# A change to a kernel

A Trainium2 kernel in Tile for eight cores. Each change is traced through the code before it is run; then its result is given, and at the end why.

## The inputs

From the reference program:

~~~python
kernel_name = 'mk_seq_postln_d1_jaxref_r4_5ff5ba'
~~~

The reference program's inputs, by name, type and shape, before any split over the cores:

~~~text
L0_attn_x: bfloat16 [4, 1024, 512]
L0_attn_wq: bfloat16 [512, 512]
L0_attn_bq: bfloat16 [512]
L0_attn_wk: bfloat16 [512, 512]
L0_attn_bk: bfloat16 [512]
L0_attn_wv: bfloat16 [512, 512]
L0_attn_bv: bfloat16 [512]
L0_attn_wo: bfloat16 [512, 512]
L0_attn_bo: bfloat16 [512]
L0_ffn_gate_w: bfloat16 [8, 512]
L0_ffn_w_gate: bfloat16 [8, 256, 512]
L0_ffn_w_up: bfloat16 [8, 256, 512]
L0_ffn_w_down: bfloat16 [8, 512, 256]
L0_ffn_sh_gate: bfloat16 [512, 512]
L0_ffn_sh_up: bfloat16 [512, 512]
L0_ffn_sh_down: bfloat16 [512, 512]
L0_ffn_se_gate_w: bfloat16 [1, 512]
~~~

## The kernel

This version passes the check below.

~~~python
import struct
import concourse.bass as bass
import concourse.tile as tile
from concourse import mybir
from concourse.kernels.custom_comms.mesh import tile_mesh_allgather_device, tile_mesh_alltoall_device
BF = mybir.dt.bfloat16
F32 = mybir.dt.float32
ACT = mybir.ActivationFunctionType
OP = mybir.AluOpType
AX = mybir.AxisListType
S_C = 3.2
SHIFT0 = 10.0
SAFE_LO, SAFE_HI = 1e-30, 1e30
MINUS1X2 = struct.unpack("<f", b"\x80\xbf\x80\xbf")[0]
def input_shard_spec():
    return {
        "L0_attn_x": (("core_a", "core_b"), None, None),
        "L0_attn_wq": ("hbm", None),
        "L0_attn_wk": ("hbm", None),
        "L0_attn_wv": ("hbm", None),
        "L0_attn_bq": ("hbm",),
    }
def kernel(tc, ins, outs):
    nc = tc.nc
    out = outs[0]
    x = ins["L0_attn_x"][0]
    pid = nc.partition_id()
    half = pid % 2
    peer = pid // 2 * 2 + (1 - half)
    with (
        tc.sbuf_pool(name="w", bufs=1) as wp,
        tc.sbuf_pool(name="a", bufs=1) as ap_,
        tc.sbuf_pool(name="wk", bufs=2) as wk,
        tc.psum_pool(name="ps", bufs=2) as psS,
        tc.psum_pool(name="pm", bufs=2) as psM,
        tc.psum_pool(name="pv", bufs=1) as psV,
    ):
        with tc.block(name="main", schedule_with_timeline_sim=True):
            def mm():
                return psM.tile([128, 512], F32, name="mm", tag="mm")
            def loadT(name, src2d, k, rows):
                t = wp.tile([128, k, rows], BF, name=name)
                nc.sync.dma_start_transpose(out=t[:], in_=src2d)
                return t
            xT = ap_.tile([128, 4, 1024], BF, name="xT")
            x_own = x[bass.ds(half * 512, 512), :]
            x_oth = x[bass.ds((1 - half) * 512, 512), :]
            wqT = loadT("wqT", ins["L0_attn_wq"][:, :], 4, 256)
            nc.sync.dma_start_transpose(out=xT[:, :, 0:512], in_=x_oth)
            wkT = loadT("wkT", ins["L0_attn_wk"][:, :], 4, 256)
            nc.sync.dma_start_transpose(out=xT[:, :, 512:1024], in_=x_own)
            wvT = loadT("wvT", ins["L0_attn_wv"][:, :], 4, 256)
            woT = wp.tile([128, 4, 512], BF, name="woT")
            wo = ins["L0_attn_wo"]
            nc.sync.dma_start_transpose(out=woT[:, 0:2, :], in_=wo[:, bass.ds(half * 256, 256)])
            nc.sync.dma_start_transpose(out=woT[:, 2:4, :], in_=wo[:, bass.ds((1 - half) * 256, 256)])
            shgT = loadT("shgT", ins["L0_ffn_sh_gate"][:, :], 4, 512)
            shuT = loadT("shuT", ins["L0_ffn_sh_up"][:, :], 4, 512)
            shdT = loadT("shdT", ins["L0_ffn_sh_down"][:, :], 4, 512)
            wgT = loadT("wgT", ins["L0_ffn_w_gate"][:, :, :].flatten_outer_dims(), 4, 2048)
            wuT = loadT("wuT", ins["L0_ffn_w_up"][:, :, :].flatten_outer_dims(), 4, 2048)
            wdT = loadT("wdT", ins["L0_ffn_w_down"][:, :, :].flatten_outer_dims(), 2, 4096)
            bqT = wp.tile([128, 2], BF, name="bqT")
            bvT = wp.tile([128, 4], BF, name="bvT")
            bv = ins["L0_attn_bv"]
            with nc.allow_non_contiguous_dma(reason="bias vectors"):
                nc.gpsimd.dma_start(out=bqT[:], in_=ins["L0_attn_bq"][:].rearrange("(j p) -> p j", p=128))
                for i, h0 in ((0, half), (2, 1 - half)):
                    nc.gpsimd.dma_start(out=bvT[:, i:i + 2],
                                        in_=bv[bass.ds(h0 * 256, 256)].rearrange("(j p) -> p j", p=128))
            bo = wp.tile([1, 512], BF, name="bo")
            nc.gpsimd.dma_start(out=bo[:], in_=ins["L0_attn_bo"][:].rearrange("(o c) -> o c", o=1))
            g9 = wp.tile([9, 512], BF, name="g9")
            nc.gpsimd.dma_start(out=g9[0:8, :], in_=ins["L0_ffn_gate_w"][:, :])
            nc.gpsimd.dma_start(out=g9[8:9, :], in_=ins["L0_ffn_se_gate_w"][:, :])
            xres = ap_.tile([128, 4, 512], BF, name="xres")
            nc.sync.dma_start(out=xres[:], in_=x_own.rearrange("(j p) c -> p j c", p=128))
            wz = wp.tile([128, 512], BF, name="wz")
            nc.vector.memset(wz[:], 0.0)
            pw = mm()
            for _ in range(16):
                nc.tensor.matmul(pw[:], lhsT=wz[:, 0:128], rhs=wz[:], start=True, stop=True)
            QA = ap_.tile([128, 2, 1024], BF, name="QA")
            QB = ap_.tile([128, 2, 1024], BF, name="QB")
            KA = ap_.tile([128, 2, 1024], BF, name="KA")
            KB = ap_.tile([128, 2, 1024], BF, name="KB")
            V = ap_.tile([128, 8, 8, 33], BF, name="V")
            warm = wp.tile([128, 1], F32, name="warm")
            nc.vector.memset(warm[:], 0.0)
            nc.scalar.activation(out=warm[:], in_=warm[:], func=ACT.Exp)
            mhalf = wp.tile([128, 1], F32, name="mhalf")
            nc.vector.memset(mhalf[:], -0.5)
            E = wp.tile([128, 128], BF, name="E")
            nc.vector.memset(E[:], 0.0)
            for src, dst in ((0, 32), (64, 96), (32, 0), (96, 64)):
                nc.vector.memset(E[src:src + 32, dst:dst + 1], S_C * S_C / 256.0)
            nc.vector.memset(V[:, :, :, 32:33], 1.0)
            for j0, j1 in ((0, 1), (1, 2)):
                for t, eng in ((KA, nc.vector), (KB, nc.gpsimd)):
                    for r in (32, 96):
                        eng.memset(t[r:r + 1, j0:j1, :].bitcast(F32), MINUS1X2)
            onesq = wp.tile([128, 128], BF, name="onesq")
            nc.vector.memset(onesq[:], 1.0)
            ones1 = wp.tile([1, 128], BF, name="ones1")
            nc.vector.memset(ones1[:], 1.0)
            identf = wp.tile([128, 128], F32, name="identf")
            ident = wp.tile([128, 128], BF, name="ident")
            nc.gpsimd.memset(identf[:], 0.0)
            nc.gpsimd.affine_select(out=identf[:], in_=identf[:], compare_op=OP.not_equal,
                                    fill=1.0, base=0, pattern=[[-1, 128]], channel_multiplier=1)
            nc.vector.tensor_copy(ident[:], identf[:])
            RS = 1.0 / 32.0 ** 0.5
            bqs = wp.tile([128, 2], F32, name="bqs")
            nc.vector.tensor_scalar(out=bqs[:], in0=bqT[:], scalar1=RS, scalar2=None, op0=OP.mult)
            ksum = ap_.tile([128, 4, 2], F32, name="ksum")
            kneg = ap_.tile([128, 4], F32, name="kneg")
            kss = ap_.tile([128, 4], F32, name="kss")
            Ejs, qsqs = {}, {}
            def k_proj(j):
                kr = wk.tile([128, 1024], BF, name="kraw")
                for hh in range(2):
                    p = mm()
                    for c in range(4):
                        nc.tensor.matmul(p[:], lhsT=wkT[:, c, j * 128:(j + 1) * 128],
                                         rhs=xT[:, c, hh * 512:(hh + 1) * 512],
                                         start=(c == 0), stop=(c == 3))
                    nc.scalar.activation(out=kr[:, hh * 512:(hh + 1) * 512], in_=p[:], func=ACT.Identity,
                                         accum_out=ksum[:, j, hh:hh + 1])
                nc.vector.tensor_scalar(out=kneg[:, j:j + 1], in0=ksum[:, j, 0:1], scalar1=ksum[:, j, 1:2],
                                        scalar2=-1.0 / 1024, op0=OP.add, op1=OP.mult)
                sqj = wk.tile([128, 256], BF, name="sqj")
                nc.scalar.activation(out=sqj[:], in_=kr[:, 0:256], func=ACT.Square,
                                     bias=kneg[:, j:j + 1], accum_out=kss[:, j:j + 1])
                Ej = wk.tile([128, 128], BF, name="Ej")
                nc.vector.tensor_scalar(out=Ej[:], in0=E[:], scalar1=kss[:, j:j + 1], scalar2=None, op0=OP.mult)
                for eng, dst, do, so in ((nc.vector, KA, 0, 0), (nc.vector, KA, 64, 64),
                                         (nc.vector, KB, 0, 32), (nc.vector, KB, 64, 96)):
                    eng.tensor_scalar(out=dst[do:do + 32, j, :], in0=kr[so:so + 32, :],
                                      scalar1=kneg[so:so + 32, j:j + 1], scalar2=None, op0=OP.add)
                Ejs[j] = Ej
            def k_shift(j, hh):
                p2 = mm()
                nc.tensor.matmul(p2[:], lhsT=Ejs[j][:], rhs=qsqs.pop((j, hh))[:], start=True, stop=True)
                sh = wk.tile([128, 512], F32, name="sh")
                nc.vector.tensor_scalar(out=sh[:].bitcast(mybir.dt.int32), in0=p2[:].bitcast(mybir.dt.int32),
                                        scalar1=0.5, scalar2=float(0x1FBD1DF5), op0=OP.mult, op1=OP.add)
                for dst, do, so in ((QA, 32, 32), (QA, 96, 96), (QB, 32, 0), (QB, 96, 64)):
                    nc.vector.tensor_scalar(out=dst[do:do + 1, j, hh * 512:(hh + 1) * 512], in0=sh[so:so + 1, :], scalar1=SHIFT0,
                                            scalar2=None, op0=OP.add)
            def q_proj(j, hh):
                p = mm()
                cols = slice(hh * 512, (hh + 1) * 512)
                for c in range(4):
                    nc.tensor.matmul(p[:], lhsT=wqT[:, c, j * 128:(j + 1) * 128], rhs=xT[:, c, cols],
                                     start=(c == 0), stop=(c == 3))
                qr = wk.tile([128, 512], BF, name="qraw", bufs=4)
                nc.scalar.activation(out=qr[:], in_=p[:], func=ACT.Identity, bias=bqs[:, j:j + 1], scale=RS)
                qsq = wk.tile([128, 512], BF, name="qsq", bufs=4)
                nc.vector.tensor_tensor(out=qsq[:], in0=qr[:], in1=qr[:], op=OP.mult)
                qsqs[j, hh] = qsq
                for dst, do, so in ((QA, 0, 0), (QA, 64, 64), (QB, 0, 32), (QB, 64, 96)):
                    nc.gpsimd.tensor_copy(dst[do:do + 32, j, cols], qr[so:so + 32, :])
            def v_proj(i, eng):
                p = mm()
                for k in range(2):
                    kt = 2 * i + k
                    for c in range(4):
                        nc.tensor.matmul(p[:, k * 256:(k + 1) * 256], lhsT=xT[:, c, kt * 128:(kt + 1) * 128],
                                         rhs=wvT[:, c, :], start=(c == 0 and k == 0), stop=(c == 3),
                                         skip_group_check=True)
                src_ = p[:].rearrange("p (k h d) -> p k h d", d=32, k=2)
                if eng == "act":
                    nc.scalar.copy(V[:, 2 * i:2 * i + 2, :, 0:32], src_)
                else:
                    nc.vector.tensor_copy(V[:, 2 * i:2 * i + 2, :, 0:32], src_)
            xresb = xres
            gT = wp.tile([128, 4, 9], BF, name="gT")
            def late_setup():
                p = mm()
                for c in range(4):
                    nc.tensor.matmul(p[:], lhsT=bvT[:, c:c + 1].to_broadcast([128, 128]), rhs=woT[:, c, :],
                                     start=(c == 0), stop=False)
                nc.tensor.matmul(p[:], lhsT=ones1[:], rhs=bo[:], start=False, stop=True)
                bob = ap_.tile([128, 512], F32, name="bob")
                nc.vector.tensor_copy(bob[:], p[:])
                for j in range(4):
                    nc.gpsimd.tensor_tensor(out=xresb[:, j, :], in0=xres[:, j, :], in1=bob[:], op=OP.add)
                pg = psM.tile([128, 4, 16], BF, name="pg", tag="mm")
                for c in range(4):
                    nc.tensor.transpose(pg[:, c, 0:9], g9[:, c * 128:(c + 1) * 128], ident[0:9, 0:9])
                nc.vector.tensor_copy(gT[:], pg[:, :, 0:9])
            of = out[:, :, :].flatten_outer_dims().rearrange("(r q p) c -> p q r c", q=4, p=128)
            ctxs = {}
            pending = []
            pvs = {}
            rcs = ap_.tile([128, 8, 8], F32, name="rcs")
            snd = [ap_.tile([128, 8, 256], BF, name="snd%d" % i) for i in range(2)]
            rcv = [ap_.tile([128, 8, 256], BF, name="rcv%d" % i) for i in range(2)]
            for t in snd:
                nc.gpsimd.memset(t[:].bitcast(F32), 0.0)
            for i, t in enumerate((woT, shgT, shuT, shdT, wgT, wuT, wdT)):
                nc.gpsimd.tensor_copy(rcv[0][:, 0, i:i + 1], t[:, 1, 0:1])
            def a_qk(pt, j, ab):
                QX, KX = ((QA, KA), (QB, KB))[ab]
                q0 = (pt % 2) * 512 + (pt // 2) * 128
                Ps = []
                for kh in range(2):
                    s = psS.tile([128, 2, 4, 128], F32, name="s", tag="s")
                    for k4 in range(4):
                        kt = kh * 4 + k4
                        for hd in range(2):
                            nc.tensor.matmul(
                                s[:, hd, k4, :],
                                lhsT=KX[64 * hd:64 * hd + 33, j, kt * 128:(kt + 1) * 128],
                                rhs=QX[64 * hd:64 * hd + 33, j, q0:q0 + 128],
                                start=True, stop=True)
                    P = wk.tile([128, 2, 4, 128], BF, name="P", bufs=6)
                    nc.scalar.activation(out=P[:], in_=s[:], func=ACT.Exp)
                    Ps.append(P)
                pending.append((pt, j, ab, Ps))
            def a_pv():
                pt, j, ab, Ps = pending.pop(0)
                if j == 0 and ab == 0:
                    pvs[0] = psV.tile([128, 8, 33], F32, name="pvacc", tag="pvacc")
                pv = pvs[0]
                for kh in range(2):
                    for hd in range(2):
                        head = 4 * j + ab + 2 * hd
                        for k4 in range(4):
                            kt = kh * 4 + k4
                            nc.tensor.matmul(pv[:, head, :], lhsT=Ps[kh][:, hd, k4, :],
                                             rhs=V[:, kt, head, :],
                                             start=(j == 0 and ab == 0 and kh == 0 and hd == 0 and k4 == 0),
                                             stop=(kt == 7), skip_group_check=True)
                if j == 1 and ab == 1:
                    c = pt // 2
                    rc = rcs[:, pt, :]
                    nc.vector.reciprocal(rc, pv[:, :, 32])
                    if pt % 2 == 0:
                        dst = snd[c % 2][:, bass.ds(peer, 1), :].rearrange("p o (h d) -> p (o h) d", d=32)
                    else:
                        ctxs[c] = wk.tile([128, 512], BF, name="ctx", bufs=3)
                        dst = ctxs[c][:, 0:256].rearrange("p (h d) -> p h d", d=32)
                    nc.vector.tensor_tensor(out=dst, in0=pv[:, :, 0:32],
                                            in1=rc.unsqueeze(2).to_broadcast([128, 8, 32]), op=OP.mult)
                    if pt % 2 == 0:
                        tile_mesh_alltoall_device(tc, rcv[c % 2][:], snd[c % 2][:],
                                                  replica_groups=[list(range(8))])
            def layernorm(dst, src, parts=1):
                st = wk.tile([128, nc.vector.BN_STATS_DIM], F32, name="st")
                nc.vector.bn_stats(out=st[:], in_=src)
                mv = wk.tile([128, nc.vector.BN_AGGR_DIM], F32, name="mv")
                nc.vector.bn_aggr(out=mv[:], in_=st[:])
                rs = wk.tile([128, 1], F32, name="rs")
                nc.vector.tensor_scalar(out=rs[:], in0=mv[:, 1:2], scalar1=1e-5, scalar2=None, op0=OP.add)
                nc.gpsimd.tensor_tensor(out=rs[:], in0=rs[:], in1=mhalf[:], op=OP.pow)
                w = 512 // parts
                for i in range(parts):
                    nc.vector.tensor_scalar(out=dst[:, i * w:(i + 1) * w], in0=src[:, i * w:(i + 1) * w],
                                            scalar1=mv[:, 0:1], scalar2=rs[:],
                                            op0=OP.subtract, op1=OP.mult)
            def transpose4(src):
                pt = psM.tile([128, 4, 128], BF, name="pt", tag="mm")
                for c in range(4):
                    nc.tensor.transpose(pt[:, c, :], src[:, c * 128:(c + 1) * 128], ident[:])
                t = wk.tile([128, 4, 128], BF, name="tT", bufs=4)
                nc.vector.tensor_copy(t[:], pt[:])
                return t
            def ffn_head(q, st):
                ctx = ctxs.pop(q)
                nc.vector.tensor_copy(ctx[:, 256:512].unsqueeze(1), rcv[q % 2][:, bass.ds(peer, 1), :])
                cT = transpose4(ctx[:])
                yield
                po = mm()
                for c in range(4):
                    nc.tensor.matmul(po[:], lhsT=cT[:, c, :], rhs=woT[:, c, :], start=(c == 0), stop=(c == 3))
                x1 = wk.tile([128, 512], F32, name="x1")
                nc.vector.tensor_tensor(out=x1[:], in0=po[:], in1=xresb[:, q, :], op=OP.add)
                x2 = wk.tile([128, 512], BF, name="x2")
                layernorm(x2[:], x1[:])
                yield
                x2T = transpose4(x2[:])
                yield
                pr = mm()
                for c in range(4):
                    nc.tensor.matmul(pr[:, 0:9], lhsT=x2T[:, c, :], rhs=gT[:, c, :], start=(c == 0), stop=(c == 3))
                sc = wk.tile([128, 9], F32, name="sc")
                nc.vector.tensor_copy(sc[:], pr[:, 0:9])
                top = wk.tile([128, 8], F32, name="top")
                nc.vector.max(top[:], sc[:, 0:8])
                nm = wk.tile([128, 1], F32, name="nm")
                nc.vector.tensor_scalar(out=nm[:], in0=top[:, 0:1], scalar1=-1.0, scalar2=None, op0=OP.mult)
                ex = wk.tile([128, 8], F32, name="ex")
                nc.scalar.activation(out=ex[:], in_=sc[:, 0:8], func=ACT.Exp, bias=nm[:])
                sg = wk.tile([128, 1], F32, name="sg")
                nc.scalar.activation(out=sg[:], in_=sc[:, 8:9], func=ACT.Tanh, scale=0.5)
                exm = wk.tile([128, 8], F32, name="exm")
                ssum = wk.tile([128, 1], F32, name="ssum")
                nc.vector.scalar_tensor_tensor(out=exm[:], in0=sc[:, 0:8], scalar=top[:, 1:2], in1=ex[:],
                                               op0=OP.is_ge, op1=OP.mult, accum_out=ssum[:])
                nc.vector.reciprocal(ssum[:], ssum[:])
                comb = wk.tile([128, 9], BF, name="comb")
                nc.vector.tensor_scalar(out=comb[:, 0:8], in0=exm[:], scalar1=ssum[:], scalar2=0.5,
                                        op0=OP.mult, op1=OP.mult)
                nc.vector.tensor_scalar(out=comb[:, 8:9], in0=sg[:], scalar1=0.25, scalar2=0.25,
                                        op0=OP.mult, op1=OP.add)
                st["x2"], st["x2T"], st["comb"] = x2, x2T, comb
                yield
                combB = wk.tile([128, 9, 128], BF, name="combB")
                for g0, n in ((5, 4), (1, 4), (0, 1)):
                    pb = mm()
                    for e in range(n):
                        nc.tensor.matmul(pb[:, e * 128:(e + 1) * 128],
                                         lhsT=comb[:, g0 + e:g0 + e + 1].to_broadcast([128, 128]),
                                         rhs=ident[:], start=(e == 0), stop=(e == n - 1), skip_group_check=True)
                    nc.vector.tensor_copy(combB[:, g0:g0 + n, :],
                                          pb[:, 0:n * 128].rearrange("p (e t) -> p e t", t=128))
                st["combB"] = combB
            def ffn_groups(q, st):
                x2T, combB = st["x2T"], st["combB"]
                y = psV.tile([128, 512], F32, name="y", tag="y")
                groups = [(8, 0), (8, 1)] + [(e, 0) for e in range(7, -1, -1)]
                hs = []
                def down(i, last):
                    e, k, h = hs[i]
                    for ht in range(2):
                        rhs = wdT[:, ht, e * 512:(e + 1) * 512] if e < 8 else shdT[:, 2 * k + ht, :]
                        nc.tensor.matmul(y[:], lhsT=h[:, ht, :], rhs=rhs,
                                         start=(i == 0 and ht == 0 and not tail), stop=(last and ht == 1))
                tail = q == 3
                lag = 2 if tail else 1
                if tail:
                    nc.tensor.matmul(y[:], lhsT=ident[:], rhs=st["x2"][:], start=True, stop=False)
                for i, (e, k) in enumerate(groups):
                    if i % 2 and (tail or (q == 2 and i >= 3)):
                        gu2 = psS.tile([128, 2, 2, 2, 128], F32, name="gu2", tag="s")
                        gu = gu2[:, 0]
                    else:
                        gu = psM.tile([128, 2, 2, 128], F32, name="gu", tag="mm")
                    for w, src in enumerate((wgT, wuT) if e < 8 else (shgT, shuT)):
                        base = e * 256 if e < 8 else k * 256
                        for ht in range(2):
                            for c in range(4):
                                nc.tensor.matmul(gu[:, w, ht, :],
                                                 lhsT=src[:, c, base + ht * 128: base + (ht + 1) * 128],
                                                 rhs=x2T[:, c, :], start=(w == 0 and c == 0 and ht == 0),
                                                 stop=(c == 3), skip_group_check=True)
                    th = wk.tile([128, 2, 128], BF, name="th", bufs=3)
                    nc.scalar.activation(out=th[:], in_=gu[:, 0], func=ACT.Tanh, scale=0.5)
                    a = wk.tile([128, 2, 128], BF, name="a_", bufs=3)
                    nc.vector.scalar_tensor_tensor(out=a[:], in0=th[:], scalar=1.0, in1=gu[:, 0],
                                                   op0=OP.add, op1=OP.mult)
                    b = wk.tile([128, 2, 128], BF, name="b_", bufs=3)
                    nc.vector.tensor_tensor(out=b[:], in0=a[:], in1=gu[:, 1], op=OP.mult)
                    h = wk.tile([128, 2, 128], BF, name="h_", bufs=3)
                    nc.vector.tensor_tensor(out=h[:], in0=b[:],
                                            in1=combB[:, e:e + 1, :].to_broadcast([128, 2, 128]), op=OP.mult)
                    hs.append((e, k, h))
                    if i >= lag:
                        down(i - lag, False)
                    yield
                for i in range(len(groups) - lag, len(groups)):
                    down(i, i == len(groups) - 1)
                mine = wk.tile([128, 512], BF, name="mine")
                if tail:
                    layernorm(mine[:], y[:], parts=2)
                else:
                    z = wk.tile([128, 512], F32, name="z")
                    nc.vector.tensor_tensor(out=z[:], in0=y[:], in1=st["x2"][:], op=OP.add)
                    layernorm(mine[:], z[:])
                parts = 2 if tail else 1
                w = 512 // parts
                every = wk.tile([128, parts, 8, w], BF, name="every")
                with tc.collective(replica_groups=[list(range(8))], shared_outs=[every[:]], sems=parts) as cc:
                    for i in range(parts):
                        cc.remote_dma_broadcast_einops(every[:, i], mine[:, i * w:(i + 1) * w],
                                                       remote_sem=cc.sems[i], repeat="R p f -> S p R f")
                    for i in range(parts):
                        cc.wait_inc(cc.sems[i], 16, acquire=[every[:, i]])
                for i in range(parts):
                    nc.sync.dma_start(out=of[:, q, :, i * w:(i + 1) * w], in_=every[:, i])
            def V2(*ks):
                for i in ks:
                    v_proj(i, "act" if i % 2 else "dve")
            astep = [0]
            def A():
                n = astep[0]
                if n >= 32:
                    if pending:
                        a_pv()
                    return False
                astep[0] += 1
                pt, r = divmod(n, 4)
                a_qk(pt, r // 2, r % 2)
                return True
            q_proj(0, 0)
            q_proj(1, 0)
            k_proj(0)
            k_shift(0, 0)
            k_proj(1)
            A()
            V2(0, 1)
            k_shift(1, 0)
            A()
            V2(2, 3)
            A()
            q_proj(0, 1)
            q_proj(1, 1)
            a_pv()
            A()
            a_pv()
            k_shift(0, 1)
            k_shift(1, 1)
            a_pv()
            for _ in range(5):
                A()
                a_pv()
            late_setup()
            def check_rows():
                ok1 = ap_.tile([128, 64], F32, name="ok1")
                okc = ap_.tile([128, 1], F32, name="okc")
                r = rcs[:].rearrange("p q h -> p (q h)")
                nc.vector.tensor_scalar(out=ok1[:], in0=r, scalar1=SAFE_LO, scalar2=None, op0=OP.is_ge)
                nc.vector.scalar_tensor_tensor(out=ok1[:], in0=r, scalar=SAFE_HI, in1=ok1[:],
                                               op0=OP.is_le, op1=OP.mult, accum_out=okc[:])
                okb = ap_.tile([128, 1], BF, name="okb")
                nc.vector.tensor_scalar(out=okb[:], in0=okc[:], scalar1=63.5, scalar2=None, op0=OP.is_ge)
                p = mm()
                nc.tensor.matmul(p[:, 0:1], lhsT=onesq[:], rhs=okb[:], start=True, stop=True)
                oks = ap_.tile([128, 16], BF, name="oks")
                nc.vector.tensor_scalar(out=oks[:], in0=p[:, 0:1].to_broadcast([128, 16]), scalar1=127.5,
                                        scalar2=None, op0=OP.is_ge)
                oka = ap_.tile([128, 8, 16], BF, name="oka")
                tile_mesh_allgather_device(tc, oka[:], oks[:], "R p f -> S p R f",
                                           replica_groups=[list(range(8))])
                okf = ap_.tile([1, 1], F32, name="okf")
                nc.vector.reduce_sum(out=okf[:], in_=oka[0:1, :, 0], axis=AX.X)
                oki = ap_.tile([1, 1], mybir.dt.int32, name="oki")
                nc.vector.tensor_copy(oki[:], okf[:])
                return oki
            sts = [{} for _ in range(4)]
            heads = [ffn_head(q, sts[q]) for q in range(4)]
            groups = [ffn_groups(q, sts[q]) for q in range(4)]
            def go(gens):
                while gens:
                    try:
                        next(gens[0])
                        return True
                    except StopIteration:
                        gens.pop(0)
                        return True
                return False
            hq, gq, gopen = [], [], 0
            credit = 0.0
            n = 0
            oki = None
            while len(groups) or gq or hq:
                step = astep[0]
                more = A()
                if n >= 1 and n % 8 == 1 and heads:
                    hq.append(heads.pop(0))
                if go(hq) is False and len(sts) and len(heads) + len(groups) < 8:
                    pass
                credit += 1.3
                if n % 8 == 7 and groups and n > 0:
                    gq.append(groups.pop(0))
                if credit >= 1 and gq:
                    go(gq)
                    credit -= 1
                if pending and (len(pending) > 1 or not more):
                    a_pv()
                while credit >= 1 and gq:
                    go(gq)
                    credit -= 1
                if not gq:
                    credit = min(credit, 1.0)
                n += 1
                if not more and not pending and oki is None:
                    oki = check_rows()
        nok = nc.values_load(oki[0:1, 0:1], min_val=0, max_val=8)
        with tc.If(nok < 8):
            for t in (QA, QB):
                for r in (32, 96):
                    nc.vector.memset(t[r:r + 1, :, :], 0.0)
            for q in range(8):
                for j in range(2):
                    for ab, (QX, KX) in enumerate(((QA, KA), (QB, KB))):
                        sel = wk.tile([128, 128], BF, name="sel")
                        nc.vector.memset(sel[:], 0.0)
                        for hd in range(2):
                            mx = wk.tile([128, 2], F32, name="mx")
                            for kh in range(2):
                                p = mm()
                                nc.tensor.matmul(p[:], lhsT=QX[64 * hd:64 * hd + 33, j, q * 128:(q + 1) * 128],
                                                 rhs=KX[64 * hd:64 * hd + 33, j, kh * 512:(kh + 1) * 512],
                                                 start=True, stop=True)
                                nc.vector.reduce_max(out=mx[:, kh:kh + 1], in_=p[:], axis=AX.X)
                            col = 64 * hd + 32
                            nc.vector.tensor_tensor(out=sel[:, col:col + 1], in0=mx[:, 0:1], in1=mx[:, 1:2],
                                                    op=OP.max)
                        p = mm()
                        nc.tensor.matmul(p[:, 0:128], lhsT=sel[:], rhs=ident[:], start=True, stop=True)
                        for r in (32, 96):
                            nc.vector.tensor_copy(QX[r:r + 1, j, q * 128:(q + 1) * 128], p[r:r + 1, 0:128])
            for q in range(4):
                for n in range(8):
                    a_qk(2 * q + n // 4, n // 2 % 2, n % 2)
                    a_pv()
                st = {}
                for _ in ffn_head(q, st):
                    pass
                for _ in ffn_groups(q, st):
                    pass
~~~

## The check

Each version is built for the chip and then run in the instruction-level simulator with its race detector on. The run must end, and the outputs must be finite and agree with the reference within bounds. A version can fail by a data race, a semaphore race, a deadlock, NaN or inf, wrong values, a read of memory that it has not written, or a refusal by the build. The simulator fills memory that was never written with NaN and refuses most reads of bytes that still belong to an earlier tile. Tile gives a tile its slot at its first write; tiles of one tag take their slots in the order in which the code first writes them, while other ready work may be reordered; a deadlock over slots is found when the kernel is built. The race detector takes semaphore waits and drains, with what follows from them, as order. Queue order serves between TensorE's matmuls and transposes, except in the row-tile case below; on another engine it does not order a compute instruction's write after an earlier compute instruction's read, whatever the distance. It also counts as data races, when nothing orders them, two engines on one PSUM bank and 32-partition quadrant, reads included; two matmuls from different row tiles of one tiling mode into one bank and quadrant; and two Pool instructions in which different Q7 cores both read or both write the same 16 partitions, the cores being counted from each operand's start partition. A wait on an engine's compute instruction covers its earlier compute instructions. Most reads of SBUF or PSUM bytes last written under another tensor's name are refused, padding included.

## Change 1, to the kernel above

~~~diff
--- before.py
+++ after.py
@@ -10,6 +10,7 @@
 AX = mybir.AxisListType
 S_C = 3.2
 SHIFT0 = 10.0
+CAP = 64
 SAFE_LO, SAFE_HI = 1e-30, 1e30
 MINUS1X2 = struct.unpack("<f", b"\x80\xbf\x80\xbf")[0]
 def input_shard_spec():
@@ -101,6 +102,14 @@
                         eng.memset(t[r:r + 1, j0:j1, :].bitcast(F32), MINUS1X2)
             onesq = wp.tile([128, 128], BF, name="onesq")
             nc.vector.memset(onesq[:], 1.0)
+            ltri = wp.tile([128, 128], BF, name="ltri")
+            nc.gpsimd.memset(ltri[:], 1.0)
+            nc.gpsimd.affine_select(out=ltri[:], in_=ltri[:], compare_op=OP.is_ge,
+                                    fill=0.0, base=0, pattern=[[1, 128]], channel_multiplier=-1)
+            iotaf = wp.tile([128, CAP], F32, name="iotaf")
+            nc.gpsimd.iota(iotaf[:], pattern=[[1, CAP]], base=1, channel_multiplier=0,
+                           allow_small_or_imprecise_dtypes=True)
+            keys = ap_.tile([128, 4, 8], F32, name="keys")
             ones1 = wp.tile([1, 128], BF, name="ones1")
             nc.vector.memset(ones1[:], 1.0)
             identf = wp.tile([128, 128], F32, name="identf")
@@ -175,6 +184,7 @@
                     nc.vector.tensor_copy(V[:, 2 * i:2 * i + 2, :, 0:32], src_)
             xresb = xres
             gT = wp.tile([128, 4, 9], BF, name="gT")
+            gTs = wp.tile([128, 4, 9], BF, name="gTs")
             def late_setup():
                 p = mm()
                 for c in range(4):
@@ -189,6 +199,10 @@
                 for c in range(4):
                     nc.tensor.transpose(pg[:, c, 0:9], g9[:, c * 128:(c + 1) * 128], ident[0:9, 0:9])
                 nc.vector.tensor_copy(gT[:], pg[:, :, 0:9])
+                nc.vector.tensor_copy(gTs[:], pg[:, :, 0:9])
+                for a, b in ((0, 1), (1, 0)):
+                    nc.vector.tensor_copy(gTs[:, :, 0:8].rearrange("p c (k t) -> p c k t", t=2)[:, :, :, a],
+                                          pg[:, :, 0:8].rearrange("p c (k t) -> p c k t", t=2)[:, :, :, b])
             of = out[:, :, :].flatten_outer_dims().rearrange("(r q p) c -> p q r c", q=4, p=128)
             ctxs = {}
             pending = []
@@ -266,7 +280,19 @@
                 t = wk.tile([128, 4, 128], BF, name="tT", bufs=4)
                 nc.vector.tensor_copy(t[:], pt[:])
                 return t
-            def ffn_head(q, st):
+            def send(q, mine):
+                parts = 2 if q == 3 else 1
+                w = 512 // parts
+                every = wk.tile([128, parts, 8, w], BF, name="every")
+                with tc.collective(replica_groups=[list(range(8))], shared_outs=[every[:]], sems=parts) as cc:
+                    for i in range(parts):
+                        cc.remote_dma_broadcast_einops(every[:, i], mine[:, i * w:(i + 1) * w],
+                                                       remote_sem=cc.sems[i], repeat="R p f -> S p R f")
+                    for i in range(parts):
+                        cc.wait_inc(cc.sems[i], 16, acquire=[every[:, i]])
+                for i in range(parts):
+                    nc.sync.dma_start(out=of[:, q, :, i * w:(i + 1) * w], in_=every[:, i])
+            def ffn_head(q, st, sparse):
                 ctx = ctxs.pop(q)
                 nc.vector.tensor_copy(ctx[:, 256:512].unsqueeze(1), rcv[q % 2][:, bass.ds(peer, 1), :])
                 cT = transpose4(ctx[:])
@@ -276,14 +302,15 @@
                     nc.tensor.matmul(po[:], lhsT=cT[:, c, :], rhs=woT[:, c, :], start=(c == 0), stop=(c == 3))
                 x1 = wk.tile([128, 512], F32, name="x1")
                 nc.vector.tensor_tensor(out=x1[:], in0=po[:], in1=xresb[:, q, :], op=OP.add)
-                x2 = wk.tile([128, 512], BF, name="x2")
+                x2 = wk.tile([128, 512], BF, name="x2", bufs=3)
                 layernorm(x2[:], x1[:])
                 yield
                 x2T = transpose4(x2[:])
                 yield
+                gw = gTs if sparse and q % 2 else gT
                 pr = mm()
                 for c in range(4):
-                    nc.tensor.matmul(pr[:, 0:9], lhsT=x2T[:, c, :], rhs=gT[:, c, :], start=(c == 0), stop=(c == 3))
+                    nc.tensor.matmul(pr[:, 0:9], lhsT=x2T[:, c, :], rhs=gw[:, c, :], start=(c == 0), stop=(c == 3))
                 sc = wk.tile([128, 9], F32, name="sc")
                 nc.vector.tensor_copy(sc[:], pr[:, 0:9])
                 top = wk.tile([128, 8], F32, name="top")
@@ -305,8 +332,39 @@
                 nc.vector.tensor_scalar(out=comb[:, 8:9], in0=sg[:], scalar1=0.25, scalar2=0.25,
                                         op0=OP.mult, op1=OP.add)
                 st["x2"], st["x2T"], st["comb"] = x2, x2T, comb
+                combB = wk.tile([128, 9, 128], BF, name="combB")
+                st["combB"] = combB
+                if sparse:
+                    mask = wk.tile([128, 8], BF, name="mask")
+                    nc.vector.tensor_scalar(out=mask[:], in0=sc[:, 0:8], scalar1=top[:, 1:2], scalar2=None,
+                                            op0=OP.is_ge)
+                    pp = mm()
+                    nc.tensor.matmul(pp[:, 0:8], lhsT=ltri[:], rhs=mask[:], start=True, stop=False,
+                                     skip_group_check=True)
+                    nc.tensor.matmul(pp[:, 128:256], lhsT=comb[:, 8:9].to_broadcast([128, 128]),
+                                     rhs=ident[:], start=False, stop=True, skip_group_check=True)
+                    nc.vector.tensor_tensor(out=keys[:, q, :], in0=pp[:, 0:8], in1=mask[:], op=OP.mult)
+                    nc.vector.tensor_copy(combB[:, 8, :], pp[:, 128:256])
+                    yield
+                    G = wk.tile([128, 512], BF, name="G", tag="qsq", bufs=4)
+                    Gv = G[:].rearrange("p (e s) -> p e s", s=CAP)
+                    nc.vector.tensor_tensor(out=Gv, in0=iotaf[:].unsqueeze(1).to_broadcast([128, 8, CAP]),
+                                            in1=keys[:, q, :].unsqueeze(2).to_broadcast([128, 8, CAP]),
+                                            op=OP.is_equal)
+                    Gw = wk.tile([128, 512], BF, name="Gw", tag="qsq", bufs=4)
+                    nc.vector.tensor_tensor(out=Gw[:].rearrange("p (e s) -> p e s", s=CAP), in0=Gv,
+                                            in1=comb[:, 0:8].unsqueeze(2).to_broadcast([128, 8, CAP]),
+                                            op=OP.mult)
+                    st["G"] = G
+                    yield
+                    pt = psM.tile([128, 4, 128], BF, name="pt", tag="mm")
+                    for c in range(4):
+                        nc.tensor.transpose(pt[:, c, :], Gw[:, c * 128:(c + 1) * 128], ident[:])
+                    S = wk.tile([128, 512], BF, name="S", tag="qraw", bufs=4)
+                    nc.vector.tensor_copy(S[:], pt[:].rearrange("p a b -> p (a b)"))
+                    st["S"] = S
+                    return
                 yield
-                combB = wk.tile([128, 9, 128], BF, name="combB")
                 for g0, n in ((5, 4), (1, 4), (0, 1)):
                     pb = mm()
                     for e in range(n):
@@ -315,7 +373,6 @@
                                          rhs=ident[:], start=(e == 0), stop=(e == n - 1), skip_group_check=True)
                     nc.vector.tensor_copy(combB[:, g0:g0 + n, :],
                                           pb[:, 0:n * 128].rearrange("p (e t) -> p e t", t=128))
-                st["combB"] = combB
             def ffn_groups(q, st):
                 x2T, combB = st["x2T"], st["combB"]
                 y = psV.tile([128, 512], F32, name="y", tag="y")
@@ -368,17 +425,98 @@
                     z = wk.tile([128, 512], F32, name="z")
                     nc.vector.tensor_tensor(out=z[:], in0=y[:], in1=st["x2"][:], op=OP.add)
                     layernorm(mine[:], z[:])
-                parts = 2 if tail else 1
-                w = 512 // parts
-                every = wk.tile([128, parts, 8, w], BF, name="every")
-                with tc.collective(replica_groups=[list(range(8))], shared_outs=[every[:]], sems=parts) as cc:
-                    for i in range(parts):
-                        cc.remote_dma_broadcast_einops(every[:, i], mine[:, i * w:(i + 1) * w],
-                                                       remote_sem=cc.sems[i], repeat="R p f -> S p R f")
-                    for i in range(parts):
-                        cc.wait_inc(cc.sems[i], 16, acquire=[every[:, i]])
-                for i in range(parts):
-                    nc.sync.dma_start(out=of[:, q, :, i * w:(i + 1) * w], in_=every[:, i])
+                send(q, mine)
+            def glu(src, base, rhs, gu):
+                for w in range(2):
+                    for ht in range(2):
+                        for c in range(4):
+                            nc.tensor.matmul(gu[:, w, ht, :],
+                                             lhsT=src[w][:, c, base + ht * 128: base + (ht + 1) * 128],
+                                             rhs=rhs(c), start=(w == 0 and c == 0 and ht == 0),
+                                             stop=(c == 3), skip_group_check=True)
+                th = wk.tile([128, 2, 128], BF, name="th", bufs=3)
+                nc.scalar.activation(out=th[:], in_=gu[:, 0], func=ACT.Tanh, scale=0.5)
+                a = wk.tile([128, 2, 128], BF, name="a_", bufs=3)
+                nc.vector.scalar_tensor_tensor(out=a[:], in0=th[:], scalar=1.0, in1=gu[:, 0],
+                                               op0=OP.add, op1=OP.mult)
+                b = wk.tile([128, 2, 128], BF, name="b_", bufs=3)
+                nc.vector.tensor_tensor(out=b[:], in0=a[:], in1=gu[:, 1], op=OP.mult)
+                return b
+            def shared(q, st):
+                hs = []
+                for k in range(2):
+                    gu = psM.tile([128, 2, 2, 128], F32, name="gu", tag="mm")
+                    b = glu((shgT, shuT), k * 256, lambda c: st["x2T"][:, c, :], gu)
+                    h = wk.tile([128, 2, 128], BF, name="h_", bufs=3)
+                    nc.vector.tensor_tensor(out=h[:], in0=b[:],
+                                            in1=st["combB"][:, 8:9, :].to_broadcast([128, 2, 128]), op=OP.mult)
+                    hs.append(h)
+                    yield
+                y = psV.tile([128, 512], F32, name="y", tag="y")
+                for i in range(4):
+                    nc.tensor.matmul(y[:], lhsT=hs[i // 2][:, i % 2, :], rhs=shdT[:, i, :],
+                                     start=(i == 0), stop=(i == 3))
+                z = wk.tile([128, 512], F32, name="z", tag="sh")
+                nc.vector.tensor_tensor(out=z[:], in0=y[:], in1=st["x2"][:], op=OP.add)
+                st["z"] = z
+            def routed(p):
+                s0, s1 = sts[2 * p], sts[2 * p + 1]
+                G0 = s0["G"][:].rearrange("p (k t s) -> p k t s", t=2, s=CAP)
+                G1 = s1["G"][:].rearrange("p (k t s) -> p k t s", t=2, s=CAP)
+                xg = xT
+                for c in range(4):
+                    ps = psS.tile([128, 2, 512], F32, name="xgp", tag="s")
+                    for b in range(2):
+                        o = ps[:, b, :].rearrange("p (k t h s) -> p k t h s", k=2, t=2, s=CAP)
+                        for i, (x2, G, j, t, h) in enumerate(
+                                ((s0["x2"], G0, 0, 0, 0), (s0["x2"], G0, 1, 1, 1),
+                                 (s1["x2"], G1, 0, 1, 0), (s1["x2"], G1, 1, 0, 1))):
+                            nc.tensor.matmul(o[:, :, t, h, :], lhsT=x2[:, c * 128:(c + 1) * 128],
+                                             rhs=G[:, 2 * b:2 * b + 2, j, :], start=(i == 0), stop=(i == 3),
+                                             skip_group_check=True)
+                    src = ps[:].rearrange("p a b -> p (a b)")
+                    if c % 2:
+                        nc.vector.tensor_copy(xg[:, c, :], src)
+                    else:
+                        nc.scalar.copy(xg[:, c, :], src)
+                    yield
+                yb = [wqT, wkT, wvT, wk.tile([128, 1024], BF, name="yb", tag="kraw")]
+                yb = [t[:].rearrange("p c f -> p (c f)") if i < 3 else t[:] for i, t in enumerate(yb)]
+                ye = [yb[e // 2][:, (e % 2) * 512:(e % 2 + 1) * 512] for e in range(8)]
+                hs = {}
+                def down(e):
+                    h = hs.pop(e)
+                    y = psV.tile([128, 512], F32, name="y", tag="y")
+                    for ht in range(2):
+                        nc.tensor.matmul(y[:], lhsT=h[:, ht, :], rhs=wdT[:, ht, e * 512:(e + 1) * 512],
+                                         start=(ht == 0), stop=(ht == 1))
+                    nc.scalar.copy(ye[e], y[:])
+                for e in range(8):
+                    if p == 1 and e % 2:
+                        gu2 = psS.tile([128, 2, 2, 2, 128], F32, name="gu2", tag="s")
+                        gu = gu2[:, 0]
+                    else:
+                        gu = psM.tile([128, 2, 2, 128], F32, name="gu", tag="mm")
+                    hs[e] = glu((wgT, wuT), e * 256, lambda c: xg[:, c, e * 128:(e + 1) * 128], gu)
+                    if e > 0:
+                        down(e - 1)
+                    yield
+                down(7)
+                yield
+                ps = psS.tile([128, 2, 512], F32, name="cmb", tag="s")
+                for k in range(4):
+                    for r, lo, e in ((0, 0, 2 * k), (1, 64, 2 * k), (0, 64, 2 * k + 1), (1, 0, 2 * k + 1)):
+                        S = sts[2 * p + r]["S"]
+                        nc.tensor.matmul(ps[:, r, :], lhsT=S[lo:lo + 64, k * 128:(k + 1) * 128],
+                                         rhs=ye[e][lo:lo + 64, :], start=(k == 0 and e == 0),
+                                         stop=(e == 7), skip_group_check=True)
+                for r in range(2):
+                    q = 2 * p + r
+                    z = sts[q]["z"]
+                    nc.vector.tensor_tensor(out=z[:], in0=ps[:, r, :], in1=z[:], op=OP.add)
+                    mine = wk.tile([128, 512], BF, name="mine")
+                    layernorm(mine[:], z[:], parts=2 if q == 3 else 1)
+                    send(q, mine)
             def V2(*ks):
                 for i in ks:
                     v_proj(i, "act" if i % 2 else "dve")
@@ -423,8 +561,14 @@
                 nc.vector.tensor_scalar(out=ok1[:], in0=r, scalar1=SAFE_LO, scalar2=None, op0=OP.is_ge)
                 nc.vector.scalar_tensor_tensor(out=ok1[:], in0=r, scalar=SAFE_HI, in1=ok1[:],
                                                op0=OP.is_le, op1=OP.mult, accum_out=okc[:])
+                okk = ap_.tile([128, 32], F32, name="okk")
+                okd = ap_.tile([128, 1], F32, name="okd")
+                nc.vector.tensor_scalar(out=okk[:], in0=keys[:].rearrange("p q e -> p (q e)"),
+                                        scalar1=CAP + 0.5, scalar2=None, op0=OP.is_le)
+                nc.vector.reduce_sum(out=okd[:], in_=okk[:], axis=AX.X)
+                nc.vector.tensor_tensor(out=okd[:], in0=okd[:], in1=okc[:], op=OP.add)
                 okb = ap_.tile([128, 1], BF, name="okb")
-                nc.vector.tensor_scalar(out=okb[:], in0=okc[:], scalar1=63.5, scalar2=None, op0=OP.is_ge)
+                nc.vector.tensor_scalar(out=okb[:], in0=okd[:], scalar1=95.5, scalar2=None, op0=OP.is_ge)
                 p = mm()
                 nc.tensor.matmul(p[:, 0:1], lhsT=onesq[:], rhs=okb[:], start=True, stop=True)
                 oks = ap_.tile([128, 16], BF, name="oks")
@@ -439,8 +583,11 @@
                 nc.vector.tensor_copy(oki[:], okf[:])
                 return oki
             sts = [{} for _ in range(4)]
-            heads = [ffn_head(q, sts[q]) for q in range(4)]
-            groups = [ffn_groups(q, sts[q]) for q in range(4)]
+            def chunk(q):
+                yield from ffn_head(q, sts[q], True)
+                yield
+                yield from shared(q, sts[q])
+            cq, rq = [], []
             def go(gens):
                 while gens:
                     try:
@@ -448,35 +595,26 @@
                         return True
                     except StopIteration:
                         gens.pop(0)
-                        return True
                 return False
-            hq, gq, gopen = [], [], 0
-            credit = 0.0
             n = 0
             oki = None
-            while len(groups) or gq or hq:
-                step = astep[0]
+            while True:
                 more = A()
-                if n >= 1 and n % 8 == 1 and heads:
-                    hq.append(heads.pop(0))
-                if go(hq) is False and len(sts) and len(heads) + len(groups) < 8:
-                    pass
-                credit += 1.3
-                if n % 8 == 7 and groups and n > 0:
-                    gq.append(groups.pop(0))
-                if credit >= 1 and gq:
-                    go(gq)
-                    credit -= 1
+                if n % 8 == 1 and n // 8 < 4:
+                    cq.append(chunk(n // 8))
+                go(cq)
+                if n == 16 or (n > 26 and not cq and n // 8 >= 3 and not rq and n < 1000):
+                    rq.append(routed(0 if n == 16 else 1))
+                    if n > 16:
+                        n = 1000
+                go(rq)
                 if pending and (len(pending) > 1 or not more):
                     a_pv()
-                while credit >= 1 and gq:
-                    go(gq)
-                    credit -= 1
-                if not gq:
-                    credit = min(credit, 1.0)
                 n += 1
-                if not more and not pending and oki is None:
+                if n > 1000 and oki is None:
                     oki = check_rows()
+                if n > 1000 and not rq:
+                    break
         nok = nc.values_load(oki[0:1, 0:1], min_val=0, max_val=8)
         with tc.If(nok < 8):
             for t in (QA, QB):
@@ -507,7 +645,7 @@
                     a_qk(2 * q + n // 4, n // 2 % 2, n % 2)
                     a_pv()
                 st = {}
-                for _ in ffn_head(q, st):
+                for _ in ffn_head(q, st, False):
                     pass
                 for _ in ffn_groups(q, st):
                     pass
~~~

### Trace

1. The diff in order.
   - Constant `CAP = 64`.
   - New tiles `ltri` (BF, 256 B), `iotaf` (F32, 256 B), `keys` [128,4,8] F32, `gTs` (a pair-swapped copy of `gT`).
   - `send` takes over the broadcast block of `ffn_groups`.
   - `ffn_head` gains `sparse`, `x2` gets bufs=3, and tiles `mask`, `pp`, `G`/`Gw` (tag `qsq`, 4) and `S` (tag `qraw`, 4) appear.
   - New `glu`, `shared` (`y` in psV, `z` with tag `sh`) and `routed` (`xgp`/`cmb` in tag `s`, `yb` over `wqT`, `wkT`, `wvT` and a `kraw` tile, `y` again).
   - `check_rows` adds a `keys` test.
   - The driver loop is rewritten with `cq`, `rq` and a changed `go`.
   - The fallback passes `False`.

2. Setup tiles. `ltri` is memset to 1.0 on Pool, then keeps entries with column minus partition >= 0, so lhsT.T @ mask is an inclusive prefix count. `iotaf` holds 1..64. Pool touches SBUF only. `gTs[:, :, 0:8]` is copied whole first, column 8 included, then a and b exchange the pair columns. Each copy is [128,4,4], with one PSUM source. Every byte is written before `gw` reads it.

3. `ffn_head` sparse. `pp[:, 0:8]` opens the bank with start=True. `pp[:, 128:256]` uses start=False on columns whose bits were just cleared, so it overwrites. Both have K=128, one row tile. `keys[:, q, :]` takes one PSUM input and one SBUF input. `combB[:, 8, :]` is written before `shared` reads it. In sparse mode nothing reads the rest of `combB`. Clean.

4. PSUM space. psS is 2 x 4 KiB (4 banks), psM 2 banks, psV `pvacc` plus `y` 2 banks: 8 in all. `xgp` and `cmb` are [128,2,512] F32, 4 KiB, the size of `s`. No growth. SBUF grows by one `x2` buffer (1 KiB) and under 1 KiB of small tiles.

5. `routed` gather. `o` is (k=2,t=2,h=2,s=64), 512 columns of one bank per b. The four writes (t,h) = (0,0),(1,1),(1,0),(0,1) are disjoint columns, and only i=0 has start=True. K=128 throughout. `xg = xT` overwrites `xT` after the projections, and each `xg[:, c, :]` gets 1024 columns. The values are consistent.

6. Driver schedule by hand. One chunk takes nine `next` calls: 1 `cT`, 2 `layernorm`, 3 `x2T`, 4 `pp`, 5 `G`, 6 `S` and the bare `yield`, 7 and 8 the two `shared` loop trips, 9 `y` and `z`. Chunk 0 is appended at n=1, so z0 is written at n=9. Because `go` no longer returns after `pop`, chunk 1's first segment also runs at n=9. z1 then falls at n=17 and z2 at n=25.

7. `routed(0)` is appended at n=16. The four `xgp` trips are n=16..19. Expert e runs at n=20+e, with `down(e - 1)` in the same trip: `down(0)` at 21, `down(3)` at 24, `down(4)` at 25, `down(6)` at 27. `down(7)` comes at 28 and the combine at 29. Within one n, `go(cq)` precedes `go(rq)`.

8. Do the slots of `z` suffice? `z = wk.tile([128, 512], F32, name="z", tag="sh")` takes the pool's bufs=2. The `k_shift` tiles of this tag are finished by then, so z0 and z1 hold both slots. Their last readers are in the combine: `nc.vector.tensor_tensor(out=z[:], in0=ps[:, r, :], in1=z[:], op=OP.add)` and the following `layernorm`, at n=29. z2's first write at n=25 therefore waits for z0's release at n=29. That alone is only a wait, since other ready work may move ahead.

9. What does z2 hold back? Its instruction reads `y[:]` from `psV.tile([128, 512], F32, name="y", tag="y")`, and psV has bufs=1. The y tiles are first written in code order: ..., `down(3)` (n=24), shared(2)'s y (n=25, through `go(cq)`), `down(4)` (n=25, through `go(rq)`). So shared(2)'s y takes the only slot and keeps it until z2's add reads it.

10. Following it round: `down(4)` needs the y slot. The slot needs z2's add. z2 needs z0's slot. z0's release needs the combine into `cmb`. The combine reads `ye[4]` to `ye[7]`, written by `nc.scalar.copy(ye[e], y[:])` in `down(4)` to `down(7)`. The cycle closes. First writes within tag `y` keep code order, so rescheduling cannot put `down(4)` before shared(2)'s y.

11. Do the other shared tags jam similarly? For `qsq`, G2 at n=21 is the fifth sparse tile and needs G0's slot. G0 is last read by `xgp` at n=19, so that closes. `qraw` takes S0..S3 in four slots. x2 of chunk 3 (n=26) needs x2 of chunk 0, last read at n=19, which is free. Only `sh` together with `y` jams.

12. Combine matmuls. `lhsT=S[lo:lo + 64, ...]` has K=64 at row 0 or 64. For r=0 the order is lo=0 (e=2k), then lo=64 (e=2k+1), both into `ps[:, 0, :]`, one bank and all quadrants. The Trainium skill's PSUM page says that different row tiles may not access one bank at the same time and leaves the ordering to software. `a_qk` differs, since there each `hd` has its own bank. This would be a bank race at run time, if the kernel were built.

13. `check_rows` counts 64 + 32 = 96 against 95.5, which is consistent, and `keys` for all four q are written by then. `ye` writes 512 columns inside the 1024 of each buffer.

14. Weighing. The slot cycle of steps 8 to 10 is fixed by code order and slot counts, and it is met while the schedule is being built. The row-tile race of step 12 would come only in the run. The forecast is a deadlock: z2 waits on the combine, while shared(2)'s y blocks `down(4)`.

Verdict before the run: it deadlocks (chance of passing: 3 in 100).

### Result

The version deadlocked.

~~~text
concourse.bass_interp.DeadlockException: Deadlock detected!
Tile z_2253 (needed by I-2254, InstTensorTensor from kernel.py::460) is waiting for a slot of tag 'sh' of pool 'wk' (bufs=2); all of that tag's slots are held by z_1272, z_1728.
Tile y_2286 (needed by I-2287, InstMatmult from kernel.py::491) is waiting for a slot of tag 'y' (without tag= or offset=, a tile's tag is its name) of pool 'pv' (bufs=1); all of that tag's slots are held by y_2248.
Tile b__2361 (needed by I-2362, InstTensorTensor from kernel.py::443) is waiting for a slot of tag 'b_' (without tag= or offset=, a tile's tag is its name) of pool 'wk' (bufs=3); all of that tag's slots are held by b__2242, b__2284, b__2327.
Tile gu_2486 (needed by I-2487, InstMatmult from kernel.py::433) is waiting for a slot of tag 'mm' of pool 'pm' (bufs=2); all of that tag's slots are held by gu_2340, gu_2461.
Tile gu2_2662 (needed by I-2663, InstMatmult from kernel.py::433) is waiting for a slot of tag 's' of pool 'ps' (bufs=2); all of that tag's slots are held by cmb_2405, gu2_2608.
If the tiles on a line above must be live at the same time, raise bufs= for their tag or give some of them another tag.
Core 0, ins I-2288, InstMatmult from kernel.py::491 deadlocked waiting for instruction I-2287, InstMatmult from kernel.py::491 to start in instruction I-2288
Core 0, ins I-2289, InstTensorCopy from kernel.py::493 deadlocked waiting for instruction I-2288, InstMatmult from kernel.py::491 to complete in instruction I-2289
Core 0, ins I-2330, InstMatmult from kernel.py::491 deadlocked waiting for instruction I-2287, InstMatmult from kernel.py::491 to start in instruction I-2330
Core 0, ins I-2332, InstTensorCopy from kernel.py::493 deadlocked waiting for instruction I-2331, InstMatmult from kernel.py::491 to complete in instruction I-2332
Core 0, ins I-2365, InstMatmult from kernel.py::491 deadlocked waiting for instruction I-2330, InstMatmult from /
~~~

## Trying a fix

Steps 8 to 10 found it: z_2253 is z2, kept out of `sh` by z_1272 and z_1728, while y_2248 blocks y_2286. A free slot for z2 is needed; idle tag `z` adds no SBUF. Step 12's row-tile race is mended too, by K=128 combine matmuls.

~~~diff
--- before.py
+++ after.py
@@ -457,5 +457,5 @@
                     nc.tensor.matmul(y[:], lhsT=hs[i // 2][:, i % 2, :], rhs=shdT[:, i, :],
                                      start=(i == 0), stop=(i == 3))
-                z = wk.tile([128, 512], F32, name="z", tag="sh")
+                z = wk.tile([128, 512], F32, name="z", tag="sh" if q < 2 else "z")
                 nc.vector.tensor_tensor(out=z[:], in0=y[:], in1=st["x2"][:], op=OP.add)
                 st["z"] = z
@@ -483,5 +483,5 @@
                 yb = [wqT, wkT, wvT, wk.tile([128, 1024], BF, name="yb", tag="kraw")]
                 yb = [t[:].rearrange("p c f -> p (c f)") if i < 3 else t[:] for i, t in enumerate(yb)]
-                ye = [yb[e // 2][:, (e % 2) * 512:(e % 2 + 1) * 512] for e in range(8)]
+                ye = [[t[:, r * 512:(r + 1) * 512] for r in range(2)] for t in yb]
                 hs = {}
                 def down(e):
@@ -491,5 +491,6 @@
                         nc.tensor.matmul(y[:], lhsT=h[:, ht, :], rhs=wdT[:, ht, e * 512:(e + 1) * 512],
                                          start=(ht == 0), stop=(ht == 1))
-                    nc.scalar.copy(ye[e], y[:])
+                    for lo, r in ((0, e % 2), (64, 1 - e % 2)):
+                        nc.scalar.copy(ye[e // 2][r][lo:lo + 64, :], y[lo:lo + 64, :])
                 for e in range(8):
                     if p == 1 and e % 2:
@@ -506,9 +507,9 @@
                 ps = psS.tile([128, 2, 512], F32, name="cmb", tag="s")
                 for k in range(4):
-                    for r, lo, e in ((0, 0, 2 * k), (1, 64, 2 * k), (0, 64, 2 * k + 1), (1, 0, 2 * k + 1)):
+                    for r in range(2):
                         S = sts[2 * p + r]["S"]
-                        nc.tensor.matmul(ps[:, r, :], lhsT=S[lo:lo + 64, k * 128:(k + 1) * 128],
-                                         rhs=ye[e][lo:lo + 64, :], start=(k == 0 and e == 0),
-                                         stop=(e == 7), skip_group_check=True)
+                        nc.tensor.matmul(ps[:, r, :], lhsT=S[:, k * 128:(k + 1) * 128],
+                                         rhs=ye[k][r], start=(k == 0), stop=(k == 3),
+                                         skip_group_check=True)
                 for r in range(2):
                     q = 2 * p + r
~~~

z0 and z1 keep the two `sh` slots; z2 and z3 take the two `z` slots, so z2's add releases y before `down(4)`. Each expert's output halves now land where the matching rows of `S` lie, so every combine matmul has K=128 and one row tile. SBUF and PSUM totals stay. The risk is a mistaken half mapping or a fault the deadlock hid in the new routed path; both look less likely than a pass. Chance of passing: 80 in 100.

The patched version passed the check.

The run confirms the two changes together, in the simulator and not on a chip: the version builds and passes. The patch cures the slot cycle, since z2 and z3 get slots of their own. The K=128 combine was not tested alone, so the run does not prove that it was needed. It costs a second `nc.scalar.copy` per expert. Another place to mend is `bufs=` of tag `sh`, at the price of more SBUF.

## Why change 1 failed

The rule that decides the case is stated with the check, and the message bears it out: tiles of one tag are first written in the order in which the code writes them. Rescheduling therefore cannot let a later `y` pass an earlier one that holds the slot while its reader waits.

Before the change, `z` had its own tag and `layernorm(mine[:], z[:])` consumed it at once, so no `z` outlived its chunk and none kept `y` from being released.

On a chip. The build stops while the instructions are being ordered, so no program exists and nothing reaches a chip.

The trace in hindsight. The forecast was right, by the real cause. Steps 8 to 10 decided it, and they hold. Step 11 slips without consequence: G2 does not need G0's slot, because Gw0, of the same tag `qsq`, is last read by the transposes at n=6 and has left a slot free. Step 2 also slips without consequence: the first copy fills all of `gTs[:]`, nine columns for each of the four chunks, and only the two exchanging copies are [128,4,4].

The row-tile conflict of step 12 was never run, since the build stopped first. The patched version does not have it: its combine reads `S[:, k * 128:(k + 1) * 128]` over all 128 partitions, one row tile per bank.

To carry over. When a tile that was consumed at once is made to live until a later phase and put on a shared tag, count its live copies against `bufs`, then follow what its waiting writer still holds, here the only `y` slot that the later phase needs.
